# Gated causal attention, two mixture-of-experts passes and a state-space convolution

A Trainium2 kernel in raw Bass, and a series of changes to it. Each change is traced through the code, then its result is given.

The kernel runs eight batches of 512 tokens through an attention phase, then through a mixture-of-experts pass, a state-space convolution and a second mixture pass. Each engine has its own program: the sync queue loads data, the Tensor engine multiplies into eight PSUM banks, the Scalar, Vector and Pool engines normalise, spread, mask and gate. `steps` peels the first and last batch and runs the six between as a loop of three trips with two batches each, with buffers such as `QE`, `qT` and `VE` held in pairs. Order between engines comes only from counted semaphores such as `a_ve`, `a_rs`, `qk_ready`, `qe_pool` and `pv_done`, whose expected values are computed from the batch number.

## The inputs

The reference program's inputs, by name, type and shape:

~~~text
L0_attn_a_x: float32 [8, 512, 128]
L0_attn_a_w_qkv: float32 [384, 128]
L0_attn_a_w_gated: float32 [128, 128]
L0_attn_a_w_proj: float32 [128, 128]
L0_attn_a_gn_weight: float32 [128]
L0_attn_a_gn_bias: float32 [128]
L0_attn_b_log_dt: float32 [128, 1]
L0_attn_b_log_A_real: float32 [128, 16]
L0_attn_b_A_imag: float32 [128, 16]
L0_attn_b_B: float32 [128, 16, 2]
L0_attn_b_C: float32 [128, 16, 2]
L0_attn_b_D: float32 [128]
L0_ffn_router_w: float32 [128, 4]
L0_ffn_router_b: float32 [4]
L0_ffn_w1: float32 [4, 128, 512]
L0_ffn_w3: float32 [4, 128, 512]
L0_ffn_w2: float32 [4, 512, 128]
~~~

## The kernel

This version passes the check below. Parts that the changes do not touch are left out, as marked.

~~~python
from contextlib import ExitStack
import numpy as np
import concourse.bass as bass
from concourse import mybir
F32 = mybir.dt.float32
F32R = mybir.dt.float32r
ALU = mybir.AluOpType
ACT = mybir.ActivationFunctionType
AX_X = mybir.AxisListType.X
P = 128
B, T, C = 8, 512, 128
NC = T // P
H, HD = 16, 8
HG = 4
E, F = 4, 512
FC = F // P
NCH = E * FC
NS = 16
EPS = 1e-5
PER_TURN = (28, 54, 38)
BEHIND = 3
LATE, PARTS = 16 * 5, 16 * 6
def constants():
# ... lines 24 to 37 left out
    head = i // HD
    same = (head[:, None] == head[None, :]).astype(np.float64)
    causal = np.broadcast_to((i[:, None] <= i[None, :]).astype(np.float64)[:, None, :], (P, HG, P))
    onehot = (head[:, None] == np.arange(H)[None, :]).astype(np.float64)
    lower = np.broadcast_to(np.tril(np.ones((E, E)), -1), (P, NC, E, E))
    tables = {
# ... lines 44 to 48 left out
    def __init__(self, eng, sem):
        self.eng, self.sem, self.base, self.k, self.loops = eng, sem, 0, 0, 0
    def did(self, ins):
        ins.then_inc(self.sem, 1)
        self.k += 1
    def link(self, ins):
        self.did(ins)
        self.wait()
    def wait(self, back=0):
        self.eng.wait_ge(self.sem, self.base + self.k - back)
def steps(eng, own, first, step, last):
    first()
    if own is None:
        with eng.Fori(0, (B - 2) // 2) as j:
            step(2 * j + 1, 1)
            step(2 * j + 2, 0)
    else:
        k0, per = own.k, PER_TURN[own.loops]
        with eng.Fori(0, (B - 2) // 2) as j:
            own.base, own.k = k0 + j * per, 0
            step(2 * j + 1, 1)
            step(2 * j + 2, 0)
            assert own.k == per, own.k
        own.base, own.k = 0, k0 + (B - 2) // 2 * per
        own.loops += 1
    last()
def build(nc, x, w5, wv, wp, gn, log_dt, log_a, a_im, bc, cc, dd, rw, rb, w1, w3, w2,
          rope, causal, same_head, head_mean, onehot, ident, lower, out):
    ctx = ExitStack()
    with ctx:
        def sem(name):
            return ctx.enter_context(nc.semaphore(name))
        def alloc(stack, name, shape, dt=F32):
            return stack.enter_context(nc.sbuf_tensor(name, shape, dt))
        bank = [ctx.enter_context(nc.psum_tensor(f"bank{i}", [P, 512], F32)) for i in range(8)]
        gate_rows = nc.dram_tensor("gate_rows", (2, 2, P * NC * E), F32, kind="Internal").ap()
        X = alloc(ctx, "X", [P, B, NC, C])
        W1 = [alloc(ctx, f"W1{s}", [P, E, F], F32R) for s in ("hi", "lo")]
        W3 = [alloc(ctx, f"W3{s}", [P, E, F], F32R) for s in ("hi", "lo")]
        ID = alloc(ctx, "ID", [P, P])
        stats = alloc(ctx, "stats", [P, NC, 6])
        mv = alloc(ctx, "mv", [P, NC, 2])
        veps = alloc(ctx, "veps", [P, NC])
        rstd = alloc(ctx, "rstd", [P, NC])
        half = alloc(ctx, "half", [P, 32])
        warm = alloc(ctx, "warm", [P, 1])
        xn = alloc(ctx, "xn", [P, NC, C])
        xnT = alloc(ctx, "xnT", [P, T])
        RW = alloc(ctx, "RW", [P, P])
        RB = alloc(ctx, "RB", [P, 1, E])
        LG = alloc(ctx, "LG", [P, NC, E])
        LD = alloc(ctx, "LD", [P, NC, E])
        LE = alloc(ctx, "LE", [P, NC, E])
        mx = alloc(ctx, "mx", [P, NC])
        GT = alloc(ctx, "GT", [P, NC, E, E])
        EQ = alloc(ctx, "EQ", [P, NC, E, E])
        LOWER = alloc(ctx, "LOWER", [P, NC, E, E])
        rank = alloc(ctx, "rank", [P, NC, E])
        pm = alloc(ctx, "pm", [P, NC, E])
        smr = alloc(ctx, "smr", [P, NC])
        G = alloc(ctx, "G", [P, NC, E])
        EULER = alloc(ctx, "EULER", [P, NS])
        xs = [[alloc(ctx, f"x{s}0", [P, T], F32R) for s in ("hi", "lo")]]
        GB = [alloc(ctx, "GB0", [P, T, E])]
        att = ExitStack()
        with att:
            QE = [alloc(att, f"QE{i}", [P, H, T]) for i in range(2)]
# ... lines 116 to 118 left out
            RP = alloc(att, "RP", [P, 4, T])
            CAUS = alloc(att, "CAUS", [P, HG, P])
            SAME = alloc(att, "SAME", [P, P])
            HMEAN = alloc(att, "HMEAN", [P, P])
            ONEHOT = alloc(att, "ONEHOT", [P, H])
            GN = alloc(att, "GN", [P, 2])
            qT = [alloc(att, f"qT{i}", [P, T]) for i in range(2)]
            kT = [alloc(att, f"kT{i}", [P, T]) for i in range(2)]
            ktok = [alloc(att, f"ktok{i}", [P, NC, C]) for i in range(2)]
            V = [alloc(att, f"V{i}", [P, NC, C]) for i in range(2)]
            VE = [alloc(att, f"VE{i}", [P, NC, HG, C]) for i in range(2)]
            PR = alloc(att, "PR", [P, 8, HG, P])
            t1 = alloc(att, "t1", [P, T])
            t2 = alloc(att, "t2", [P, T])
            SG = [alloc(att, f"SG{i}", [P, T]) for i in range(2)]
# ... lines 134 to 139 left out
            gsm = alloc(att, "gsm", [P, 8])
        W1raw, W3raw = QE[0][:, 8:12, :], QE[0][:, 12:16, :]
        W2raw = VE[0][:].rearrange("p c i h -> p (c i) h")
        W2 = [alloc(ctx, f"W2{s}", [P, NCH, C], F32R) for s in ("hi", "lo")]
# ... lines 144 to 146 left out
        DD = alloc(ctx, "DD", [P, 1])
        DT = alloc(ctx, "DT", [P, 1])
        L2 = alloc(ctx, "L2", [P, B, 2, NS])
        tmp = alloc(ctx, "tmp", [P, B, 2, NS])
        K = alloc(ctx, "K", [P, B])
# ... lines 152 to 158 left out
        XT = alloc(ctx, "XT", [P, B, T])
        DK = alloc(ctx, "DK", [P, B, P])
# ... lines 161 to 172 left out
        KINDS = {"T": 1, "q": 1, "k": 1, "v": 1, "kt": 1, "gn": 0, "proj": 0, "qs": 0, "ks": 0, "g": 0}
# ... lines 174 to 210 left out
        def ready_for(eng, kind, m):
            eng.wait_ge(made[kind], m + 1)
            return bank[6 + KINDS[kind]]
# ... lines 214 to 218 left out
        def batch(m):
            return X[:, m:m + 1] if isinstance(m, int) else X[:, bass.ds(m, 1)]
        def tiles(m):
            return [batch(m)[:, 0, c, :] for c in range(NC)]
        def beside(k, *parts):
            for part in parts:
                if k in part:
                    part[k]()
        def begun(i, n):
            return not (isinstance(i, int) and i < n)
        block = ctx.enter_context(nc.Block())
        @block.sync
        def _(sp):
# ... lines 232 to 235 left out
            for dst, src in ((RP[:], rope), (ONEHOT[:], onehot), (Wv[:], wv)):
                sp.dma_start(dst, src).then_inc(rope_in, 16)
            late = ((CAUS[:], causal), (SAME[:], same_head), (HMEAN[:], head_mean), (Wp[:], wp),
                    (GN[:], gn))
# ... lines 240 to 282 left out
        def _(pe):
# ... lines 284 to 289 left out
            def project(kind, i, m, p):
                ps = free_for(pe, kind, m)
                pe.wait_ge(xnT_ready, m + 1)
                pe.matmul(ps[:], Wq5[:, i, :], xnT[:], start=True, stop=True).then_inc(made[kind], 1)
# ... lines 294 to 305 left out
            def scores(n, p, s):
                c, hg = divmod(s, HG)
                if c == 0:
                    pe.wait_ge(qe_act, 12 * n + 3 * hg + 3)
                    pe.wait_ge(qe_pool, 4 * n + hg + 1)
                k = 4 * n + c
                if begun(k, 1):
                    if hg < 3:
                        pe.wait_ge(p_dve, 3 * (k - 1) + hg + 1)
                    else:
                        pe.wait_ge(sc_copied, k)
# ... lines 317 to 328 left out
            def mix_v(n, p, c):
                cs = slice(c * P, (c + 1) * P)
                if c == 0 and begun(n, 1):
                    pe.wait_ge(y_sb, n)
                if c:
                    pe.wait_ge(st_sb, 3 * n + c)
                    pe.matmul(bank[4][:, cs], STsb[:, c, :], qT[p][:, cs], start=True, stop=False,
                              skip_group_check=True)
                pe.wait_ge(p_dve, 12 * n + 3 * c + 3)
                pe.wait_ge(p_pool, 4 * n + c + 1)
                for i in range(HG):
                    for hg in range(HG):
                        mm = pe.matmul(bank[4][32 * hg:32 * hg + 32, cs],
                                       VE[p][:, c, i, 32 * hg:32 * hg + 32],
                                       PR[:, (4 * c + hg) % 8, i, :],
                                       start=(c == 0 and i == 0), stop=(i == HG - 1),
                                       skip_group_check=True)
                mm.then_inc(pv_done, 1)
            def group_mean(m):
                pe.wait_ge(gm_ready, m + 1)
                ps = free_for(pe, "gn", m)
                pe.matmul(ps[:, 0:2], HMEAN[:], gmv[:], start=True, stop=True).then_inc(made["gn"], 1)
            def project_out(m):
                pe.wait_ge(og_ready, m + 1)
                ps = free_for(pe, "proj", m)
                for c in range(NC):
                    mm = pe.matmul(ps[:, c * P:(c + 1) * P], og[:, c * P:(c + 1) * P], Wp[:],
                                   start=True, stop=True)
                mm.then_inc(made["proj"], 1)
            def step(n, p, extra={}, front=True, tail=True):
                q = 1 - p
                for s in range(16):
                    scores(n, p, s)
                    if s in (4, 7, 10):
                        state(n, p, s // 3 - 1)
                    if s == 1 and tail:
                        mix_v(n - 1, q, 3)
                    if s == 4 and tail:
                        group_mean(n - 1)
                    if s == 5:
                        if front:
                            front_T(n + 1, q)
                        mix_v(n, p, 0)
                    if s == 8 and tail:
                        project_out(n - 1)
                    if s == 9:
                        mix_v(n, p, 1)
                    if s == 13:
                        mix_v(n, p, 2)
                    if front:
                        for at, kind, i in ((7, "q", 0), (9, "qs", 1), (10, "k", 2), (11, "ks", 3),
                                            (13, "g", 4)):
                            if s == at:
                                project(kind, i, n + 1, q)
                        if s == 12:
                            project_v(n + 1, q)
                        if s == 14:
                            front_kt(n + 1, q)
                    beside(s, extra)
# ... lines 388 to 437 left out
            def convolve(b):
                pe.wait_ge(s_xT, b + 1)
                pe.wait_ge(dk_ready, b + 1)
                pe.wait_ge(mix["xd"], B - 2 if b < 2 else B - 1 if b < B - 2 else B)
                if b:
                    pe.wait_ge(x3_done, b)
                for c in range(NC):
                    cs = slice(c * P, (c + 1) * P)
                    for l in range(b + 1):
                        mm = pe.matmul(bank[6][:, cs], XT[:, b - l, cs], DK[:, l, :],
                                       start=(l == 0), stop=(l == b))
                mm.then_inc(s_y, 1)
            def front_at(g, later=0):
                return {7 + later: lambda: tile_T(g), 10 + later: lambda: logits(g)}
            def tail_at(g):
                return {0: lambda: down(g, NCH - 3), 1: lambda: down(g, NCH - 2),
                        2: lambda: down(g, NCH - 1), 5: lambda: tile_back(g)}
            def turn_at(b):
                return {14: lambda: turn(b)}
            def mixture_step(g, p, *others):
                pe.wait_ge(mix["lx"], g + 1)
                for k in range(NCH):
                    up(g, p, k)
                    if k >= BEHIND:
                        down(g, k - BEHIND)
                    beside(k, *others)
            def first_step(n, p):
                mixture_step(n, p, tail_at(n - 1), front_at(n + 1), turn_at(n - 1))
            def second_step(n, p):
                mixture_step(B + n, p, tail_at(B + n - 1), front_at(B + n + 1),
                             {4: lambda: pe.wait_ge(x3_done, B)})
            pe.wait_ge(att_in, 32)
            front_T(0, 0)
            for kind, i in (("q", 0), ("qs", 1), ("k", 2), ("ks", 3)):
                project(kind, i, 0, 0)
            pe.wait_ge(rope_in, 48)
            project_v(0, 0)
            project("g", 4, 0, 0)
            front_kt(0, 0)
            pe.wait_ge(ve_zero, 2)
            pe.wait_ge(v_ready, 5)
            pe.wait_ge(late_in, LATE)
            pe.wait_ge(zero_set, 5)
            steps(pe, None, lambda: step(0, 0, tail=False), step, lambda: step(
                B - 1, 1, {5: lambda: tile_T(0), 9: lambda: logits(0)}, front=False))
            pe.wait_ge(p_dve, 3 * NC * B)
            pe.wait_ge(w_lo[0], 1)
            pe.wait_ge(w_lo[1], 1)
            steps(pe, None, lambda: mixture_step(0, 0, front_at(1), {
                0: lambda: mix_v(B - 1, 1, 3), 2: lambda: (
                    pe.wait_ge(w_lo[2], 1), pe.wait_ge(y_sb, B)),
                3: lambda: group_mean(B - 1), 8: lambda: project_out(B - 1)}), first_step,
                lambda: mixture_step(B - 1, 1, {
                    1: lambda: convolve(0), 3: lambda: convolve(1),
                    5: lambda: pe.wait_ge(x3_done, 2), 8: lambda: convolve(2),
                    10: lambda: convolve(3), 12: lambda: convolve(4), 14: lambda: convolve(5)},
                    tail_at(B - 2), front_at(B, 1), turn_at(B - 2)))
            steps(pe, None, lambda: mixture_step(B, 0, tail_at(B - 1), front_at(B + 1), {
                10: lambda: convolve(B - 2), 14: lambda: turn(B - 1),
                15: lambda: convolve(B - 1)}), second_step,
                lambda: mixture_step(2 * B - 1, 1, tail_at(2 * B - 2)))
            for k in (0, 1, 2, 5):
                tail_at(2 * B - 1)[k]()
        @block.scalar
        def _(act):
            def spread(m, p, k):
                hg, i = divmod(k, 3)
                h = 4 * hg + (0, 2, 3)[i]
                if k == 0:
                    act.wait_ge(qk_ready, 2 * m + 1)
                nc.scalar.activation(QE[p][:, h, :], qT[p][:], ACT.Copy,
                                     scale=ONEHOT[:, h:h + 1]).then_inc(qe_act, 1)
            def copy_T(m):
                ps = ready_for(act, "T", m)
                nc.scalar.activation(xnT[:], ps[:], ACT.Copy).then_inc(xnT_ready, 1)
            def copy_v(m, p):
                ps = ready_for(act, "v", m)
                nc.scalar.activation(V[p][:].rearrange("p c h -> p (c h)"), ps[:], ACT.Copy)\
                    .then_inc(v_ready, 1)
                pv = ps[:].rearrange("p (c g i d) -> p c g i d", c=NC, g=HG, i=HG)
                vv = VE[p][:].rearrange("p c i (g j d) -> p c i g j d", g=HG, j=HG)
                for i in range(HG):
                    nc.scalar.activation(vv[:, :, i, :, i, :], pv[:, :, :, i, :], ACT.Copy)\
                        .then_inc(v_ready, 1)
            def gate(m, p):
                ps = ready_for(act, "g", m)
                nc.scalar.activation(SG[p][:], ps[:], ACT.Silu).then_inc(sg_ready, 1)
            def copy_kt(m, p):
                ps = ready_for(act, "kt", m)
                nc.scalar.activation(ktok[p][:].rearrange("p c h -> p (c h)"), ps[:], ACT.Copy)\
                    .then_inc(ktok_ready, 1)
            def copy_scores(n, c):
                k = 4 * n + c
                if begun(k, 2):
                    act.wait_ge(pv_done, k - 1)
                act.wait_ge(sc_ready, 16 * n + 4 * c + 4)
                nc.scalar.activation(PR[:, (4 * c + 3) % 8].rearrange("p i t -> p (i t)"), bank[3][:],
                                     ACT.Copy).then_inc(sc_copied, 1)
            def read_y(m):
                act.wait_ge(pv_done, 4 * m + 4)
                nc.scalar.activation(Ysb[:], bank[4][:], ACT.Copy).then_inc(y_sb, 1)
            def step(n, p, extra={}, front=True, tail=True):
                q = 1 - p
                if tail:
                    read_y(n - 1)
                copy_scores(n, 0)
                if front:
                    copy_T(n + 1)
                beside(0, extra)
                copy_scores(n, 1)
                beside(1, extra)
                if front:
                    for k in range(3):
                        spread(n + 1, q, k)
                copy_scores(n, 2)
                beside(2, extra)
                if front:
                    for k in range(3, 6):
                        spread(n + 1, q, k)
                    copy_v(n + 1, q)
                    gate(n + 1, q)
                copy_scores(n, 3)
                if front:
                    for k in range(6, 12):
                        spread(n + 1, q, k)
                    copy_kt(n + 1, q)
            def first():
                copy_T(0)
                act.wait_ge(rope_in, 48)
                act.wait_ge(ve_zero, 2)
                for k in range(12):
                    spread(0, 0, k)
                    if k == 2:
                        copy_v(0, 0)
                        gate(0, 0)
                        copy_kt(0, 0)
                step(0, 0, tail=False)
            def high(i, dst, raw):
                act.wait_ge(w_in[i], 16)
                nc.scalar.activation(dst[0][:], raw, ACT.Copy).then_inc(w_hi[i], 1)
            def mixture_front(g, p):
                act.wait_ge(mix["T"], g + 1)
                if begun(g, 1):
                    act.wait_ge(mix["lx"], g)
                    act.wait_ge(mix["lg"], g)
                nc.scalar.activation(xnT[:], bank[7][:], ACT.Copy).then_inc(mix["xT"], 1)
                if begun(g, 2):
                    act.wait_ge(mix["b"], NCH * (g - 1))
                nc.scalar.activation(xs[p][0][:], bank[7][:], ACT.Copy).then_inc(mix["hx"], 1)
            def hidden_high(g, k):
                act.wait_ge(mix["h"], NCH * g + k + 1)
                nc.scalar.activation(hs[k % 4][0][:], hf[k % 2][:], ACT.Copy)\
                    .then_inc(mix["hi"], 1)
            def turned(b):
                act.wait_ge(s_T, b + 1)
                dst = XT[:, b, :] if isinstance(b, int) else (
                    XT[:, bass.ds(b, 1), :].rearrange("p o t -> p (o t)"))
                nc.scalar.activation(dst, bank[7][:], ACT.Copy).then_inc(s_xT, 1)
            def diagonal(l):
                act.wait_ge(k_ready, 1)
                nc.scalar.activation(DK[:, l, :], ID[:], ACT.Copy, scale=K[:, l:l + 1])\
                    .then_inc(dk_ready, 1)
            def front_at(g, p, later=0):
                return {8 + later: lambda: mixture_front(g, p)}
            def tail_at(g):
                return {0: lambda: hidden_high(g, NCH - 1)}
            def turn_at(b):
                return {15: lambda: turned(b)}
            def mixture_step(g, p, *others):
                for k in range(NCH):
                    i = NCH * g + k
                    act.wait_ge(mix["a"], i + 1)
                    if begun(i, 2):
                        act.wait_ge(mix["h"], i - 1)
                    nc.scalar.activation(sa[k % 2][:], bank[k % 2][:], ACT.Silu)\
                        .then_inc(mix["sa"], 1)
                    if k:
                        hidden_high(g, k - 1)
                    beside(k, *others)
            def first_step(n, p):
                mixture_step(n, p, tail_at(n - 1), front_at(n + 1, 1 - p), turn_at(n - 1))
            def second_step(n, p):
                mixture_step(B + n, p, tail_at(B + n - 1), front_at(B + n + 1, 1 - p))
            act.wait_ge(half_set, 1)
            nc.scalar.activation(warm[:], half[:, 0:1], ACT.Silu)
            steps(act, None, first, step, lambda: step(B - 1, 1, {
                0: lambda: high(0, W1, W1raw), 1: lambda: (high(1, W3, W3raw), mixture_front(0, 0)),
                2: lambda: high(2, W2, W2raw)}, front=False))
            read_y(B - 1)
            steps(act, None, lambda: mixture_step(0, 0, front_at(1, 1)), first_step,
                  lambda: mixture_step(B - 1, 1, tail_at(B - 2), front_at(B, 0, 1), turn_at(B - 2),
                                       {k: lambda k=k: diagonal(k) for k in range(B)}))
            steps(act, None, lambda: mixture_step(B, 0, tail_at(B - 1), front_at(B + 1, 1), {
                15: lambda: turned(B - 1)}), second_step,
                lambda: mixture_step(2 * B - 1, 1, tail_at(2 * B - 2)))
            tail_at(2 * B - 1)[0]()
        @block.vector
        def _(dve):
            own = Own(dve, dve_own)
            tt, ts, stt = nc.vector.tensor_tensor, nc.vector.tensor_scalar, nc.vector.scalar_tensor_tensor
            def norm_stats(src, st, mv_, ve, ready):
                for c in range(NC):
                    own.did(nc.vector.bn_stats(st[:, c, :], src[c]))
                wait_apart(dve, dve_own, own.base + own.k)
                for c in range(NC):
                    own.did(nc.vector.bn_aggr(mv_[:, c, :], st[:, c, :]))
                own.wait()
                ts(ve, mv_[:, :, 1], EPS, None, ALU.add).then_inc(ready, 1)
            def norm_apply(dst, src, mv_, rs, done):
                for c in range(NC):
                    a = ts(dst[:, c, :], src[c], mv_[:, c, 0:1], rs[:, c:c + 1],
                           ALU.subtract, ALU.mult)
                a.then_inc(done, 1)
            def a_stats(m):
                if isinstance(m, int):
                    dve.wait_ge(*[(x_first, 16), (x_second, 16)][m])
                norm_stats(tiles(m), stats, mv, veps[:], a_ve)
# ... lines 655 to 659 left out
            def rope_half(m, p, kind, i, dst):
                ps = ready_for(dve, kind, m)
                if kind == "q" and begun(m, 2):
                    dve.wait_ge(og_ready, m - 1)
                if kind == "k":
                    dve.wait_ge(qk_ready, 2 * m + 1)
                tt(dst[:], ps[:], RP[:, i, :], ALU.mult).then_inc(rope_done, 1)
            def rope_add(m, dst, i):
                dve.wait_ge(rope_done, 4 * m + 2 * i + 2)
                tt(dst[:], t1[:], t2[:], ALU.add).then_inc(qk_ready, 1)
            def mask(n, p, s):
                c, hg = divmod(s, HG)
                if hg == 3:
                    return
                if hg == 0 and begun(4 * n + c, 2):
                    dve.wait_ge(pv_done, 4 * n + c - 1)
                dve.wait_ge(sc_ready, 16 * n + s + 1)
                tt(PR[:, s % 8], bank[hg][:].rearrange("p (i t) -> p i t", i=HG), CAUS[:],
                   ALU.mult).then_inc(p_dve, 1)
            def state(n, p, c):
                dve.wait_ge(st_ready, 3 * n + c)
                if begun(n, 1):
                    dve.wait_ge(pv_done, 4 * (n - 1) + c + 1)
                tt(STsb[:, c, :], bank[5][:, 0:C], SAME[:], ALU.mult).then_inc(st_sb, 1)
            def group_a(m):
                dve.wait_ge(y_sb, m + 1)
                own.did(nc.vector.bn_stats(gs6[:], Ysb[:]))
                wait_apart(dve, dve_own, own.base + own.k)
                own.link(nc.vector.bn_aggr(gmv[:], gs6[:]))
                stt(out=gmv[:, 1:2], in0=gmv[:, 0:1], scalar=gmv[:, 0:1], in1=gmv[:, 1:2],
                    op0=ALU.mult, op1=ALU.add).then_inc(gm_ready, 1)
            def group_b(m):
                ps = ready_for(dve, "gn", m)
                nc.vector.tensor_copy(gst[:], ps[:, 0:2]).then_inc(gn_read, 1)
                dve.wait_ge(gn_read, m + 1)
                own.link(stt(out=gsm[:, 0:1], in0=gst[:, 0:1], scalar=gst[:, 0:1], in1=gst[:, 1:2],
                             op0=ALU.mult, op1=ALU.subtract))
                ts(gsm[:, 1:2], gsm[:, 0:1], -1.0, EPS, ALU.mult, ALU.add).then_inc(gv_ready, 1)
            def group_c(m, p):
                dve.wait_ge(gr_ready, m + 1)
                own.link(tt(gsm[:, 3:4], gsm[:, 2:3], GN[:, 0:1], ALU.mult))
                own.link(stt(out=gsm[:, 4:5], in0=gst[:, 0:1], scalar=gsm[:, 3:4], in1=GN[:, 1:2],
                             op0=ALU.mult, op1=ALU.subtract))
                dve.wait_ge(sg_ready, m + 1)
                own.link(ts(t1[:], Ysb[:], gsm[:, 3:4], gsm[:, 4:5], ALU.mult, ALU.subtract))
                tt(og[:], t1[:], SG[p][:], ALU.mult).then_inc(og_ready, 1)
            def add_to_x(m, ps, done):
                xb = batch(m).rearrange("p o c h -> p (o c h)")
                tt(xb, ps[:], xb, ALU.add).then_inc(done, 1)
            def residual(m):
                add_to_x(m, ready_for(dve, "proj", m), x1_done)
            def step(n, p, extra={}, front=True, tail=True):
                q = 1 - p
                for s in range(16):
                    mask(n, p, s)
                    if s == 0 and front:
                        a_stats(n + 1)
                    if s in (5, 8, 11):
                        state(n, p, s // 3)
                    if s == 2 and tail:
                        group_a(n - 1)
                    if s == 3 and front:
                        a_apply(n + 1)
                    if s == 5 and tail:
                        group_b(n - 1)
                    if s == 6 and tail:
                        group_c(n - 1, q)
                    if s == 8 and tail:
                        residual(n - 1)
                    if front:
                        if s == 7:
                            rope_half(n + 1, q, "q", 0, t1)
                        if s == 9:
                            rope_half(n + 1, q, "qs", 1, t2)
                            rope_add(n + 1, qT[q], 0)
                        if s == 10:
                            rope_half(n + 1, q, "k", 2, t1)
                        if s == 11:
                            rope_half(n + 1, q, "ks", 3, t2)
                            rope_add(n + 1, kT[q], 1)
                    beside(s, extra)
            def first():
                a_stats(0)
                a_apply(0)
                dve.wait_ge(rope_in, 48)
                rope_half(0, 0, "q", 0, t1)
                rope_half(0, 0, "qs", 1, t2)
                rope_add(0, qT[0], 0)
                rope_half(0, 0, "k", 2, t1)
                rope_half(0, 0, "ks", 3, t2)
                rope_add(0, kT[0], 1)
                for hg in range(HG):
                    h = 4 * hg + 1
                    ts(QE[0][:, h, :], qT[0][:], ONEHOT[:, h:h + 1], None, ALU.mult)\
                        .then_inc(qe_pool, 1)
                dve.wait_ge(late_in, LATE)
                step(0, 0, tail=False)
                dve.wait_ge(x_rest, 16 * (B - 2))
            def low_part(i, dst, raw):
                dve.wait_ge(w_hi[i], 1)
                tt(dst[1][:], raw, dst[0][:].bitcast(F32), ALU.subtract).then_inc(w_lo[i], 1)
            def m_stats(g, b):
                norm_stats(tiles(b), stats, mv, veps[:], mix["ve"])
            def m_normed(g, b):
                dve.wait_ge(mix["rs"], g + 1)
                if begun(g, 1):
                    dve.wait_ge(mix["T"], g)
                norm_apply(xn, tiles(b), mv, rstd, mix["xn"])
            def s_normed(b):
                dve.wait_ge(s_rs, b + 1)
                dve.wait_ge(mix["T"], b + 3)
                norm_apply(xns, tiles(b), smv, srs, s_xn)
            def low_x(g, p):
                dve.wait_ge(mix["hx"], g + 1)
                tt(xs[p][1][:], xnT[:], xs[p][0][:].bitcast(F32), ALU.subtract)\
                    .then_inc(mix["lx"], 1)
# ... lines 776 to 786 left out
            def route_c(g):
                own.wait()
                tt(LD[:], LG[:], mx[:].unsqueeze(2).to_broadcast([P, NC, E]), ALU.subtract)\
                    .then_inc(mix["ld"], 1)
                own.did(tt(EQ[:], EQ[:], LOWER[:], ALU.mult))
            def route_d():
                own.wait()
                own.did(tt(GT[:], GT[:], EQ[:], ALU.add))
            def route_e():
                own.wait()
                own.did(nc.vector.tensor_reduce(rank[:], GT[:], AX_X, ALU.add))
            def route_f(g):
                own.wait()
                dve.wait_ge(mix["le"], g + 1)
                own.did(stt(out=pm[:], in0=rank[:], scalar=1.5, in1=LE[:],
                            op0=ALU.is_lt, op1=ALU.mult))
            def route_g(g):
                own.wait()
                own.link(nc.vector.tensor_reduce(smr[:], pm[:], AX_X, ALU.add))
                own.link(nc.vector.reciprocal(smr[:], smr[:]))
                if begun(g, 1):
                    dve.wait_ge(mix["gst"], 16 * g)
                tt(G[:], pm[:], smr[:].unsqueeze(2).to_broadcast([P, NC, E]), ALU.mult)\
                    .then_inc(mix["gates"], 1)
            def hidden(g, k):
# ... lines 812 to 822 left out
            def gated(g, p, e):
# ... lines 824 to 829 left out
                dst = oacc if e == 0 else otmp
                tt(dst[:], bank[4 + e % 2][:], GB[p][:, :, e], ALU.mult).then_inc(mix["og"], 1)
                dve.wait_ge(mix["og"], o + 1)
                if e:
# ... lines 834 to 838 left out
            def m_residual(g, b):
                dve.wait_ge(mix["ob"], g + 1)
                add_to_x(b, bank[6], mix["xd"])
            def s_stats(b):
                wait_apart(dve, mix["xd"], b + 1)
                norm_stats(tiles(b), sst, smv, sve[:], s_ve)
            def s_residual(b):
                dve.wait_ge(s_y, b + 1)
                add_to_x(b, bank[6], x3_done)
            def front_at(g, b, p, later=0):
                return {1 + 2 * later: lambda: m_stats(g, b), 4 + later: lambda: m_normed(g, b),
                        9 + later: lambda: low_x(g, p), 12 + later: lambda: route_a(g),
                        13 + later: lambda: route_b(g), 14 + later: lambda: route_c(g)}
            def gates_at(g):
                return {0: lambda: (route_d(), route_e()), 1: lambda: route_f(g),
                        2: lambda: route_g(g)}
            def tail_at(g, b, p):
                return {0: lambda: low(g, NCH - 1), 3: lambda: gated(g, p, E - 1),
                        6: lambda: m_residual(g, b)}
            def turn_at(b):
                return {8: lambda: s_stats(b), 10: lambda: s_normed(b)}
            def mixture_step(g, p, *others):
                for k in range(NCH):
                    hidden(g, k)
                    if k:
                        low(g, k - 1)
                    if k in (7, 11, 15):
                        gated(g, p, k // 4 - 1)
                    beside(k, gates_at(g), *others)
            def first_step(n, p):
                q = 1 - p
                mixture_step(n, p, tail_at(n - 1, n - 1, q), front_at(n + 1, n + 1, q),
                             turn_at(n - 1))
            def second_step(n, p):
                q = 1 - p
                mixture_step(B + n, p, tail_at(B + n - 1, n - 1, q),
                             front_at(B + n + 1, n + 1, q))
            nc.vector.memset(half[:], -0.5).then_inc(half_set, 1)
            nc.vector.memset(RW[:], 0.0).then_inc(zero_set, 1)
            for i in range(HG):
# ... lines 879 to 884 left out
            steps(dve, own, lambda: mixture_step(0, 0, front_at(1, 1, 1), {
                0: lambda: group_a(B - 1), 4: lambda: group_b(B - 1),
                6: lambda: group_c(B - 1, 1), 9: lambda: residual(B - 1)}), first_step,
                lambda: mixture_step(B - 1, 1, {2: lambda: s_residual(0)},
                                     tail_at(B - 2, B - 2, 0), front_at(B, 0, 0, 1), turn_at(B - 2), {
# ... lines 890 to 900 left out
        def _(pool):
            own = Own(pool, pool_own)
            tt, ts = nc.gpsimd.tensor_tensor, nc.gpsimd.tensor_scalar
            def spread(m, p, hg):
                h = 4 * hg + 1
                if hg == 0:
                    wait_apart(pool, qk_ready, 2 * m + 1)
                ts(QE[p][:, h, :], qT[p][:], ONEHOT[:, h:h + 1], None, ALU.mult).then_inc(qe_pool, 1)
            def inverse_root(ready, k, out_, in_, n, done):
                pool.wait_ge(ready, k + 1)
                tt(out_, in_, half[:, 0:n], ALU.pow).then_inc(done, 1)
            def mask(n, c):
                pool.wait_ge(sc_copied, 4 * n + c + 1)
                pr = PR[:, (4 * c + 3) % 8]
                tt(pr, pr, CAUS[:], ALU.mult).then_inc(p_pool, 1)
            def layer_root(m):
                inverse_root(a_ve, m, rstd[:], veps[:], NC, a_rs)
            def group_root(m):
                inverse_root(gv_ready, m, gsm[:, 2:3], gsm[:, 1:2], 1, gr_ready)
            def step(n, p, extra={}, front=True, tail=True):
                if front:
                    layer_root(n + 1)
                mask(n, 0)
                if tail:
                    group_root(n - 1)
                beside(0, extra)
                mask(n, 1)
                beside(1, extra)
                for c in (2, 3):
                    if front:
                        spread(n + 1, 1 - p, 2 * c - 4)
                    mask(n, c)
                    beside(c, extra)
                    if front:
                        spread(n + 1, 1 - p, 2 * c - 3)
            def first():
                pool.wait_ge(late_in, LATE)
                step(0, 0, tail=False)
            def kernel_terms():
                pool.wait_ge(par_in, PARTS)
                free = [2]
                def new():
                    free[0] += 1
                    return rows[:, free[0] - 1, :]
                def mul(a, b):
                    o = new()
                    own.link(tt(o, a, b, ALU.mult))
                    return o
                def add(a, b, op=ALU.add, o=None):
                    o = new() if o is None else o
                    own.link(tt(o, a, b, op))
                    return o
                def lin(a, m, c):
                    o = new()
                    own.link(ts(o, a, m, c, ALU.mult, ALU.add))
                    return o
                def exp(a):
                    o = new()
                    own.link(tt(o, EULER[:], a, ALU.pow))
                    return o
                ld = new()
                own.link(nc.gpsimd.tensor_copy(ld, DT[:].to_broadcast([P, NS])))
                dt_ = exp(ld)
                zr = lin(mul(dt_, exp(rows[:, 0, :])), -0.5, 0.0)
                zi = lin(mul(dt_, rows[:, 1, :]), 0.5, 0.0)
                one = lin(zr, -1.0, 1.0)
                zi2 = mul(zi, zi)
                den = add(mul(one, one), zi2)
                minus = lin(zr, 0.0, -1.0)
                iden = new()
                own.link(tt(iden, den, minus, ALU.pow))
                ar = mul(add(lin(mul(zr, zr), -1.0, 1.0), zi2, ALU.subtract), iden)
                ai = mul(lin(zi, 2.0, 0.0), iden)
                br, bi, cr, ci = (BC4[:, i] for i in range(4))
                pr_ = add(mul(br, cr), mul(bi, ci), ALU.subtract)
                pi_ = add(mul(br, ci), mul(bi, cr))
                w = lin(mul(dt_, iden), 0.5, 0.0)
                er, ei = mul(w, one), mul(w, zi)
                add(mul(pr_, er), mul(pi_, ei), ALU.subtract, L2[:, 0, 0, :])
                add(mul(pr_, ei), mul(pi_, er), ALU.add, L2[:, 0, 1, :])
                return ar, ai, add, mul, lin
            def kernel_powers(re, im, add, mul, lin):
                for k in range(3):
# ... lines 984 to 986 left out
                    u, v = tmp[:, 0:n, 0, :], tmp[:, 0:n, 1, :]
                    own.did(tt(u, low[:, :, 1, :], iv, ALU.mult))
                    own.did(tt(v, low[:, :, 1, :], rv, ALU.mult))
                    own.did(tt(high[:, :, 0, :], low[:, :, 0, :], rv, ALU.mult))
                    own.link(tt(high[:, :, 1, :], low[:, :, 0, :], iv, ALU.mult))
                    own.did(tt(high[:, :, 0, :], high[:, :, 0, :], u, ALU.subtract))
                    own.link(tt(high[:, :, 1, :], high[:, :, 1, :], v, ALU.add))
# ... lines 994 to 1000 left out
                own.did(tt(K[:, 0:1], L2[:, 0, 0, 0:1], DD[:], ALU.add))
                nc.gpsimd.tensor_copy(K[:, 1:B], L2[:, 1:B, 0, 0]).then_inc(k_ready, 1)
            def m_root(g):
                inverse_root(mix["ve"], g, rstd[:], veps[:], NC, mix["rs"])
            def s_root(b):
                inverse_root(s_ve, b, srs[:], sve[:], NC, s_rs)
            def low_part(i, dst, raw):
                pool.wait_ge(w_hi[i], 1)
                tt(dst[1][:], raw, dst[0][:].bitcast(F32), ALU.subtract).then_inc(w_lo[i], 1)
            def exps(g):
                pool.wait_ge(mix["ld"], g + 1)
                e16 = EULER[:, 0:NC * E].rearrange("p (c e) -> p c e", e=E)
                tt(LE[:], e16, LD[:], ALU.pow).then_inc(mix["le"], 1)
            def first_step(n, p):
                m_root(n + 1)
                s_root(n - 1)
                exps(n + 1)
            def second_step(n, p):
                m_root(B + n + 1)
                exps(B + n + 1)
            pool.wait_ge(half_set, 1)
            layer_root(0)
            for v in VE:
                nc.gpsimd.memset(v[:], 0.0).then_inc(ve_zero, 1)
            nc.gpsimd.memset(EULER[:], float(np.e)).then_inc(euler_set, 1)
            pool.wait_ge(euler_set, 1)
            pool.wait_ge(rope_in, 48)
            def last():
                m_root(0)
                step(B - 1, 1, {1: lambda: low_part(0, W1, W1raw), 3: lambda: exps(0)}, front=False)
            steps(pool, None, first, step, last)
            m_root(1)
            group_root(B - 1)
            terms = kernel_terms()
            exps(1)
            kernel_powers(*terms)
            steps(pool, None, lambda: None, first_step, lambda: (
                m_root(B), s_root(B - 2), exps(B)))
            m_root(B + 1)
            s_root(B - 1)
            exps(B + 1)
            steps(pool, None, lambda: None, second_step, lambda: None)
def launch_arrays(inputs):
    def f(name):
        return np.ascontiguousarray(inputs[name])
# ... lines 1046 to 1059 left out
def kernel(**inputs):
# ... lines 1061 to 1064 left out
    args = [nc.dram_tensor(n, a.shape, mybir.dt.from_np(a.dtype), kind="ExternalInput").ap()
            for n, a in arrays.items()]
    out = nc.dram_tensor("out", (B, T, C), F32, kind="ExternalOutput").ap()
# ... lines 1068 to 1070 left out
~~~

## The check

Each version is built for the chip and then run in the instruction-level simulator with its race detector on. The run must end, and the outputs must be finite and agree with the reference within bounds. A version can fail by a data race (a PSUM bank conflict among them), a semaphore race, a deadlock, NaN or inf, wrong values, a read of memory that it has not written, or a refusal by the build. The simulator fills memory that was never written with NaN and refuses most reads of bytes that still belong to an earlier tile.

## Change 1, to the kernel above

~~~diff
--- before.py
+++ after.py
@@ -934,6 +934,9 @@
                     if front:
                         spread(n + 1, 1 - p, 2 * c - 3)
             def first():
+                layer_root(0)
+                for hg in range(HG):
+                    spread(0, 0, hg)
                 pool.wait_ge(late_in, LATE)
                 step(0, 0, tail=False)
             def kernel_terms():
@@ -1019,7 +1022,6 @@
                 m_root(B + n + 1)
                 exps(B + n + 1)
             pool.wait_ge(half_set, 1)
-            layer_root(0)
             for v in VE:
                 nc.gpsimd.memset(v[:], 0.0).then_inc(ve_zero, 1)
             nc.gpsimd.memset(EULER[:], float(np.e)).then_inc(euler_set, 1)
~~~

The change moves `layer_root(0)` from before the `VE` memsets into the Pool engine's `first()` and adds four `spread(0, 0, hg)` calls there, leaving the Vector engine's `first()` as it was. Two things are to be checked: whether `a_rs` can still be raised for batch 0 behind the wait on `rope_in`, and whether each `QE[0]` slice has one ordered writer and `qe_pool` the count `scores` expects.

`layer_root(0)` now follows `pool.wait_ge(rope_in, 48)`, a count of three loads at 16 each from the sync queue. Its own wait is `a_ve` at 1, raised by `a_stats(0)`, which the Vector engine runs before it needs `rstd`. The call occurs once, so `rstd` gets one write for batch 0 and `a_rs` reaches 1. This place holds.

In the Pool engine's `first()`, `spread(0, 0, hg)` takes `h = 4 * hg + 1` and writes heads 1, 5, 9 and 13 of `QE[0]` once `qk_ready` is 1. The Vector engine raises that count in `rope_add(0, qT[0], 0)`. It then runs both key halves and `rope_add(0, kT[0], 1)`, and its loop writes the same four heads. That loop waits on no `qe_pool` count, so the Vector write of head 1 is unordered against the Pool write: a data race.

The two products are equal, but a second fault could change values. `qe_pool` totals 8, while `scores` asks batch 1 for only 5 to 8, so its waits pass without batch 1's spreads. The clash on `QE[0]` arises first, in batch 0.

Verdict: it fails with a data race.

Result: the version failed with a data race.

~~~text
RaceCondition: Single-core race (core 0)
WRITE(QE0) without proper synchronization with prior op WRITE(QE0) which is Pool instruction #10, but this WRITE is only synchronized with Pool instructions through #9.
Prior Instruction I-6889 :  PL TensorScalarPtr wait:S[qk_ready]>=1 out=[dt.float32@QE0_set+512:[[8192, 128], [1, 512]]] in=[dt.float32@qT0_set:[[512, 128], [1, 512]], dt.float32@ONEHOT_set+1:[[16, 128], [1, 1]]] op0=AluOpType.mult reverse0=False op1=AluOpType.bypass reverse1=False apply_transpose=False is_tensor_scalar_addr=False is_scalar_tensor_tensor=False is_tensor_tensor_scan=False negate_second_output=False  update:S[qe_pool]++1
[cut]
~~~

## Change 2, to the kernel above

~~~diff
--- before.py
+++ after.py
@@ -563,8 +563,6 @@
                     copy_kt(n + 1, q)
             def first():
                 copy_T(0)
-                act.wait_ge(rope_in, 48)
-                act.wait_ge(ve_zero, 2)
                 for k in range(12):
                     spread(0, 0, k)
                     if k == 2:
~~~

The change removes the Scalar engine's waits on `rope_in` and `ve_zero` between `copy_T(0)` and the first `spread` in `first()`. Two things are to be checked: whether another wait orders the load of `ONEHOT` before `spread(0, 0, 0)` reads it, and whether another wait orders the Pool engine's memset of `VE[0]` before `copy_v(0, 0)` writes there.

`spread(0, 0, 0)` still carries `act.wait_ge(qk_ready, 2 * m + 1)`, which is `qk_ready` at 1. The Vector engine raises that in `rope_add(0, qT[0], 0)`, and its own `dve.wait_ge(rope_in, 48)` stands before the first `rope_half`. The three loads at 16 each, `ONEHOT` among them, are thus complete before the Scalar engine reads it. This place holds through the chain.

`copy_v(0, 0)` writes `V[0]` and four strided parts of `VE[0]` after `ready_for(act, "v", m)`. On the Tensor queue `project_v(0, 0)` stands before `pe.wait_ge(ve_zero, 2)`, so `made["v"]` rises ahead of that wait. The `made["T"]` and `qk_ready` counts lead back through `xn` and `a_rs` to the Pool engine's `layer_root(0)`. The memset of `VE[0]` comes after that call on the Pool queue, and `ve_zero` is what reports it.

The Scalar engine is therefore ordered behind the root but not behind the memset. The Trainium skill's page "Trainium Architecture — The Big Picture" says engines synchronize only through semaphores. The two writes of `VE[0]` race, and a late memset would erase copied values.

Verdict: it fails with a data race.

Result: the version failed with a data race.

~~~text
RaceCondition: Single-core race (core 0)
WRITE(VE0) without proper synchronization with prior op WRITE(VE0) which is Pool instruction #7, but this WRITE is only synchronized with Pool instructions through #6.
Prior Instruction I-6881 :  PL Memset out=[dt.float32@VE0_set:[[2048, 128], [1, 2048]]] mode=Const constant=0  update:S[ve_zero]++1
Current Instruction I-3325 : ACT Activation out=[dt.float32@VE0_set:[[2048, 128], [512, 4], [32, 4], [1, 8]]] in=[dt.float32@bank7_set:[[512, 128], [32, 16], [1, 8]], 0, 1, 0] func=ActivationFunctionType.Copy  update:S[v_ready]++1
~~~

## Change 3, to the kernel above

~~~diff
--- before.py
+++ after.py
@@ -91,7 +91,6 @@
         veps = alloc(ctx, "veps", [P, NC])
         rstd = alloc(ctx, "rstd", [P, NC])
         half = alloc(ctx, "half", [P, 32])
-        warm = alloc(ctx, "warm", [P, 1])
         xn = alloc(ctx, "xn", [P, NC, C])
         xnT = alloc(ctx, "xnT", [P, T])
         RW = alloc(ctx, "RW", [P, P])
@@ -563,8 +562,6 @@
                     copy_kt(n + 1, q)
             def first():
                 copy_T(0)
-                act.wait_ge(rope_in, 48)
-                act.wait_ge(ve_zero, 2)
                 for k in range(12):
                     spread(0, 0, k)
                     if k == 2:
@@ -618,8 +615,8 @@
                 mixture_step(n, p, tail_at(n - 1), front_at(n + 1, 1 - p), turn_at(n - 1))
             def second_step(n, p):
                 mixture_step(B + n, p, tail_at(B + n - 1), front_at(B + n + 1, 1 - p))
-            act.wait_ge(half_set, 1)
-            nc.scalar.activation(warm[:], half[:, 0:1], ACT.Silu)
+            act.wait_ge(rope_in, 48)
+            act.wait_ge(ve_zero, 2)
             steps(act, None, first, step, lambda: step(B - 1, 1, {
                 0: lambda: high(0, W1, W1raw), 1: lambda: (high(1, W3, W3raw), mixture_front(0, 0)),
                 2: lambda: high(2, W2, W2raw)}, front=False))
@@ -748,10 +745,6 @@
                 rope_half(0, 0, "k", 2, t1)
                 rope_half(0, 0, "ks", 3, t2)
                 rope_add(0, kT[0], 1)
-                for hg in range(HG):
-                    h = 4 * hg + 1
-                    ts(QE[0][:, h, :], qT[0][:], ONEHOT[:, h:h + 1], None, ALU.mult)\
-                        .then_inc(qe_pool, 1)
                 dve.wait_ge(late_in, LATE)
                 step(0, 0, tail=False)
                 dve.wait_ge(x_rest, 16 * (B - 2))
@@ -934,6 +927,9 @@
                     if front:
                         spread(n + 1, 1 - p, 2 * c - 3)
             def first():
+                layer_root(0)
+                for hg in range(HG):
+                    spread(0, 0, hg)
                 pool.wait_ge(late_in, LATE)
                 step(0, 0, tail=False)
             def kernel_terms():
@@ -1019,7 +1015,6 @@
                 m_root(B + n + 1)
                 exps(B + n + 1)
             pool.wait_ge(half_set, 1)
-            layer_root(0)
             for v in VE:
                 nc.gpsimd.memset(v[:], 0.0).then_inc(ve_zero, 1)
             nc.gpsimd.memset(EULER[:], float(np.e)).then_inc(euler_set, 1)
~~~

The change drops the `warm` activation, moves the Scalar engine's `rope_in` and `ve_zero` waits ahead of `copy_T(0)`, and moves the Vector engine's batch-0 `QE[0]` writes and `layer_root(0)` into the Pool engine's `first()`. Two things are to be checked: whether the moved waits and `layer_root(0)` leave the start-up free of a cycle, and whether `QE[0]` and `qe_pool` are complete when `scores` relies on them.

The Scalar engine now waits for `rope_in` at 48 and `ve_zero` at 2 before `copy_T(0)`. The first counts three sync-queue loads. The second counts two Pool memsets that stand directly behind `half_set`, a Vector memset, so neither needs the Scalar engine. `layer_root(0)`, now behind `rope_in`, waits for `a_ve` at 1 from `a_stats(0)`, then raises `a_rs` to 1 for `a_apply(0)`. The chain runs one way: root, `xn`, transpose, `copy_T(0)`, projections, `qk_ready`. `layer_root(1)` asks for `a_ve` at 2, raised after `a_apply(0)` on the Vector queue, so `rstd` has one ordered write per batch. The dropped `warm` was written by one activation and is read by no printed line.

The Pool engine is now the sole writer of heads 1, 5, 9 and 13 of `QE[0]` in batch 0. `rope_in` covers `ONEHOT`, and `qk_ready` at 1 covers `qT[0]`, raised before the Vector engine needs any score. The four spreads put `qe_pool` at 4, and `scores` asks for `4 * n + hg + 1`, which is 1 to 4 for batch 0. Later batches add four each, so every wait matches its own slice.

Verdict: it passes the check.

Result: the version passed the check.

## Change 4, to the kernel above

~~~diff
--- before.py
+++ after.py
@@ -485,8 +485,8 @@
             pe.wait_ge(w_lo[1], 1)
             steps(pe, None, lambda: mixture_step(0, 0, front_at(1), {
                 0: lambda: mix_v(B - 1, 1, 3), 2: lambda: (
-                    pe.wait_ge(w_lo[2], 1), pe.wait_ge(y_sb, B)),
-                3: lambda: group_mean(B - 1), 8: lambda: project_out(B - 1)}), first_step,
+                    group_mean(B - 1), pe.wait_ge(w_lo[2], 1), pe.wait_ge(y_sb, B)),
+                6: lambda: project_out(B - 1)}), first_step,
                 lambda: mixture_step(B - 1, 1, {
                     1: lambda: convolve(0), 3: lambda: convolve(1),
                     5: lambda: pe.wait_ge(x3_done, 2), 8: lambda: convolve(2),
~~~

The change moves `group_mean(B - 1)` on the Tensor engine from slot 3 to slot 2, ahead of the waits on `w_lo[2]` and `y_sb`, and `project_out(B - 1)` from slot 8 to slot 6. Two things are to be checked: whether `gm_ready` can reach `B` without Tensor engine work issued after slot 2, and whether `og_ready` can reach `B` without Tensor engine work issued after slot 6.

`group_mean(B - 1)` waits for `gm_ready` at 8. The Vector engine raises it in `group_a(B - 1)`, in its slot 0 behind `hidden(0, 0)`, after `y_sb` reaches 8. `read_y(B - 1)` on the Scalar engine raises `y_sb` once `pv_done` is 32, from `mix_v(B - 1, 1, 3)` in Tensor slot 0. Only Tensor work issued before the moved call is involved. The `w_lo[2]` and `y_sb` waits still precede `down(0, 0)` at `k` 3.

`project_out(B - 1)` waits for `og_ready` at 8, from `group_c(B - 1, 1)` in Vector slot 6. By then the Tensor queue has issued `up` 0 to 6, `down` 0 to 3 and `group_mean`. Vector slot 1 raises `mix["ve"]` to 2, so the Pool engine's `m_root(1)` passes and lets `m_normed(1, 1)` run in slot 4. `group_b` follows there on `made["gn"]`, raises `gv_ready` to 8, and `group_root(B - 1)` raises `gr_ready` to 8 for `group_c`. `group_b` has also read bank 6 before `og_ready` rises, so `project_out` overwrites nothing unread. Both waits are met.

Verdict: it passes the check.

Result: the version passed the check.
